# A change to a kernel

A Trainium2 kernel in raw Bass. Each change is traced through the code before it is run; then its result is given, and at the end why.

## The inputs

From the reference program:

~~~python
kernel_name = 'mk_metaformer_d2_conv_nhwc256_r4_8f92ba'
~~~

The reference program's inputs, by name, type and shape:

~~~text
x: float32 [4, 16, 16, 64]
L0_conv_Wq: float32 [64, 64]
L0_conv_Wk: float32 [64, 64]
L0_conv_Wv: float32 [64, 64]
L0_conv_w_lr: float32 [64]
L0_conv_w_forget: float32 [64]
L0_conv_w_eta: float32 [64]
L0_conv_w1_0: float32 [64, 128]
L0_conv_w2_0: float32 [128, 64]
L0_conv_w1_1: float32 [64, 128]
L0_conv_w2_1: float32 [128, 64]
L0_ffn_Wr: float32 [64, 8]
L0_ffn_br: float32 [8]
L0_ffn_ln_g: float32 [8, 64]
L0_ffn_ln_b: float32 [8, 64]
L0_ffn_W1: float32 [8, 64, 256]
L0_ffn_b1: float32 [8, 256]
L0_ffn_W2: float32 [8, 256, 64]
L0_ffn_b2: float32 [8, 64]
L1_conv_w1: float32 [1, 1, 64, 16]
L1_conv_b1: float32 [1, 1, 1, 16]
L1_conv_w2: float32 [3, 3, 64, 16]
L1_conv_b2: float32 [1, 1, 1, 16]
L1_conv_w3: float32 [1, 1, 64, 1]
L1_conv_b3: float32 [1, 1, 1, 1]
L1_ffn_U_i: float32 [64, 64]
L1_ffn_V_i: float32 [64, 64]
L1_ffn_b_i: float32 [64]
L1_ffn_U_f: float32 [64, 64]
L1_ffn_V_f: float32 [64, 64]
L1_ffn_b_f: float32 [64]
L1_ffn_U_c: float32 [64, 64]
L1_ffn_V_c: float32 [64, 64]
L1_ffn_b_c: float32 [64]
L1_ffn_U_o: float32 [64, 64]
L1_ffn_V_o: float32 [64, 64]
L1_ffn_b_o: float32 [64]
~~~

## The kernel

This version passes the check below. Parts that the changes do not touch are left out, as marked.

~~~python
from contextlib import ExitStack
import concourse.bass as bass
from concourse import mybir
import numpy as np
F32 = mybir.dt.float32
ALU = mybir.AluOpType
ACT = mybir.ActivationFunctionType
AX = mybir.AxisListType.X
B, T, C, D = 4, 16, 16, 64
DE = 128
NTOK = B * T * C
NT = NTOK // 128
E, H, HC = 8, 256, 2
W = 16
S = W * W
PADW = W + 2
KAPPA = 0.044715
RT2PI = float(np.sqrt(2.0 / np.pi))
LSTM_UN = 32
FILL, FILL_N = 4, 512
LEAD = 6
AFTER = (8, 14, 10, 4, 0, 20, 4, 28)
BUSY = (10, 4, 4, 2, 2, 0, 5, 5, 4, 0, 4, 2)
MEM_UN = 4
TP = T + MEM_UN
def wide(ap, n):
    return bass.AP(ap.tensor, ap.offset, [*ap.ap, [0, n]])
def mid(ap, n):
    return bass.AP(ap.tensor, ap.offset, [ap.ap[0], [0, n], *ap.ap[1:]])
def build(nc, i_, out):
    with ExitStack() as ctx:
        def sb(name, shape):
            return ctx.enter_context(nc.sbuf_tensor(name, shape, F32))
        names = {}
        def sem(name):
            if name not in names:
                names[name] = ctx.enter_context(nc.semaphore(name))
            return names[name]
        bk = ctx.enter_context(nc.psum_tensor("bk", [128, 8, 512], F32))
        ident = sb("ident", [128, 128])
        wqkv = sb("wqkv", [128, 3 * D])
        wgate = sb("wgate", [128, 3])
# ... lines 43 to 58 left out
        b3 = sb("b3", [128, 1])
        lu = sb("lu", [D + 1, 3, D])
        lv = sb("lv", [D, 3, D])
        notfirst = sb("notfirst", [128, NT * E])
# ... lines 63 to 80 left out
        KK = sb("KK", [128, NT, 2 * D])
        QV = sb("QV", [128, NT, 2 * D])
# ... lines 83 to 89 left out
        mem = sb("mem", [128, 5 * B * 2 * DE])
        def part(base, n, k):
            return mem[:, base:base + n * k].rearrange("p (n k) -> p n k", n=n)
        WB = B * 2 * DE
        P = part(0, B, 2 * DE)
        M = part(WB, B, 2 * DE)
        Me = part(2 * WB, B, 2 * DE)
        Pf = part(3 * WB, B, 2 * DE)
        Q = part(4 * WB, B, 2 * DE)
        w21T = sb("w21T", [128, B, DE])
# ... lines 100 to 119 left out
        FW = sb("FW", [128, 2 * DE])
# ... lines 121 to 123 left out
        XT = KK
        x2A = sb("x2A", [128, NTOK])
        t1T = sb("t1T", [128, NTOK])
        L = sb("L", [128, NT, E])
# ... lines 128 to 140 left out
        yT = [sb(f"yT{n}", [128, NTOK // 2]) for n in range(2)]
        fold = sb("fold", [128, D])
        pick3 = sb("pick3", [128, E])
        halves = QV[:, :, :].rearrange("p n c -> p (n c)")
        W3 = halves[:, 0:NTOK // 2].bitcast(mybir.dt.bfloat16)
        sel = halves[:, NTOK // 2:NTOK].bitcast(mybir.dt.bfloat16)
        rest = KK[:, :, :].rearrange("p n c -> p (n c)")
        c1a = sb("c1a", [D + 1, D + 1])
        c1b = sb("c1b", [D + 1, D + 1])
        xcT = x2A[0:D + 1]
        img = [sb(f"img{n}", [128, PADW, PADW]) for n in range(2)]
        zim = [sb(f"zim{n}", [128, PADW, PADW]) for n in range(2)]
        rz = [sb(f"rz{n}", [128, S]) for n in range(2)]
        sc0 = sb("sc0", [128, NT, D + 1])
        b3n = sb("b3n", [128, 1])
        A3 = part(3 * WB - NT * D, NT, D)
        scanned = part(3 * WB, NT, D + 1)
        prod = part(4 * WB, NT, D + 1)
        t3T = part(0, S + 2 * LSTM_UN, B)[0:D + 1]
        hring = sb("hring", [D + 1, LSTM_UN, B])
        hist = part((S + 2 * LSTM_UN) * B, S + LSTM_UN, B)[0:D]
        lvh = sb("lvh", [D + 1, 3, D])
        gp = sb("gp", [D, B, 3])
        og = sb("og", [D, B])
        cs = [sb(f"cs{n}", [D, B, 3]) for n in range(2)]
        warm = sb("warm", [1, 2])
        idle = ctx.enter_context(nc.sbuf_tensor("idle", [128, 128 + FILL_N], mybir.dt.bfloat16))
        def inner(t):
            return t[:, 1:1 + W, 1:1 + W]
        block = ctx.enter_context(nc.Block())
        @block.sync
        def _(sp):
            sp.dma_start(xs[:, :, :], i_["x"]).then_inc(sem("ld_x"), 16)
            for dst, key, s in ((ident[:, :], "ident", "ld_id"), (wqkv[:, :], "wqkv", "ld_a"), (wgate[:, :], "wgate", "ld_a"),
                                (gaff[:, :], "gaff", "ld_g"), (gsel[:, :, :], "gsel", "ld_g"), (memw[:, :], "memw", "ld_m"),
                                (lng[:, :], "lng", "ld_w1"), (lnb[:, :], "lnb", "ld_w1"), (w1[:, :, :], "w1", "ld_w1"),
                                (w2[:, :, :, :], "w2", "ld_w2"), (b2[:, :], "b2", "ld_w2"),
                                (wr[D:128, :], "wr", "ld_r"), (br[:, :], "br", "ld_r"), (notfirst[:, :], "notfirst", "ld_r"),
                                (c1p[:, :, :], "c1p", "ld_c1"), (c1last[:, :], "c1last", "ld_c1"),
                                (w3[:, :], "w3", "ld_3"), (b3[:, :], "b3", "ld_3"), (cb2[:, :], "cb2", "ld_3"),
                                (lu[:, :, :], "lu", "ld_l"), (lv[:, :, :], "lv", "ld_l"),
                                (cw[:, :, :, :], "cw", "ld_cw")):
                sp.dma_start(dst, i_[key]).then_inc(sem(s), 16)
            sp.wait_ge(sem("x_done"), 1)
            sp.dma_start(out, xs[:, :, :]).then_inc(sem("stored"), 16)
            sp.wait_ge(sem("stored"), 16)
        @block.gpsimd
        def _(pool):
            nc.gpsimd.memset(idle[:, :], 0.0)
            nc.gpsimd.memset(xnT[:, :], 0.0).then_inc(sem("idle"), 1)
            for t in (*kcur, h1T, dT, dh1T):
                nc.gpsimd.memset(t[:, :, :], 0.0)
            nc.gpsimd.memset(M[:, :, :], 0.0)
            nc.gpsimd.memset(gates[:, :, :, :], 0.0)
            nc.gpsimd.memset(lrtok[:, :], 0.0)
            nc.gpsimd.memset(kk[:, :, S:], 0.0)
            nc.gpsimd.memset(vT[:, :, S:], 0.0)
            nc.gpsimd.memset(sc0[:, :, :], 0.0)
            nc.gpsimd.memset(gp[:, :, :], 0.0)
            for t in (*img, *zim):
                nc.gpsimd.memset(t[:, :, :], 0.0)
            nc.gpsimd.memset(qq[:, :], 0.0)
            nc.gpsimd.memset(warm[:, :], 0.0).then_inc(sem("cleared"), 1)
            def prefetch(t, n):
                nc.gpsimd.tensor_copy(kcur[n][:, :, 0:C], kview(kk, t))
                nc.gpsimd.tensor_copy(vcur[n][:, :, :], kview(vT, t))
                nc.gpsimd.tensor_copy(gcur[n][:, :, :], gates[:, :, :, bass.ds(t, 1)].rearrange("p g b o -> p g (b o)"))
                nc.gpsimd.tensor_copy(lrcur[n][:, :], lrtok[:, bass.ds(t, 1)]).then_inc(sem("pre"), 1)
            def kview(tile, t, lo=0):
                return tile[lo:128, :, bass.ds(t * C, C)]
            pool.wait_ge(sem("cleared"), 1)
            pool.wait_ge(sem("gates"), 5)
            pool.wait_ge(sem("kkT_a"), 2)
            pool.wait_ge(sem("kkT_v"), 2)
            prefetch(0, 0)
            with nc.gpsimd.Fori(0, T, MEM_UN) as i:
                for u in range(MEM_UN):
                    t = i + u
                    n = u % 2
                    pool.wait_ge(sem("pre"), t + 1)
                    pool.wait_ge(sem("m_new"), t + 1)
                    nc.gpsimd.tensor_tensor(Me[:, :, :], M[:, :, :], wide(gcur[n][:, 0, :], 2 * DE), ALU.mult)
                    nc.gpsimd.tensor_tensor(Pf[:, :, :], P[:, :, :], wide(gcur[n][:, 1, :], 2 * DE),
                                            ALU.mult).then_inc(sem("decayed"), 1)
                    pool.wait_ge(sem("decayed"), t + 1)
                    nc.gpsimd.tensor_tensor(Q[:, :, :], Pf[:, :, :], Me[:, :, :], ALU.add).then_inc(sem("Q"), 1)
                    prefetch(t + 1, 1 - n)
            pool.wait_ge(sem("pre"), T + 1)
            nc.gpsimd.memset(h1F[0:D, :], 0.0).then_inc(sem("h1F_zeros"), 1)
            nc.gpsimd.memset(w1g[:, :, :], 0.0)
            nc.gpsimd.memset(x2A[:, :], 0.0).then_inc(sem("zeros"), 1)
            pool.wait_ge(sem("zeros"), 1)
            pool.wait_ge(sem("ld_w1"), 48)
            nc.gpsimd.tensor_tensor(w1g[0:D, :, :], w1[0:D, :, :], wide(lng[:, :], H), ALU.mult).then_inc(sem("w1g"), 1)
            pool.wait_ge(sem("f_y"), 2)
            pool.wait_ge(sem("w1g"), 1)
            nc.gpsimd.memset(W3, 0.0).then_inc(sem("zeros3"), 1)
            HU = LSTM_UN // 2
            nc.gpsimd.memset(hring[:, :, :], 0.0).then_inc(sem("h_saved"), HU + 1)
            with nc.gpsimd.Fori(0, S, LSTM_UN) as i:
                for u in (0, HU):
                    pool.wait_ge(sem("h_new"), i + (u + HU + 1))
                    nc.gpsimd.tensor_copy(hist[:, bass.ds(i + u, HU), :], hring[0:D, u:u + HU, :]).then_inc(sem("h_saved"), HU)
        @block.tensor
        def _(pe):
            up = ident[64:128, 64:128]
            def busy(count, bank):
                for _ in range(count):
                    nc.tensor.matmul(bk[:, bank, 0:512], idle[:, 0:128], idle[:, 128:128 + 512], start=True, stop=True)
            def keep_busy(place, bank):
                for _ in range(BUSY[place]):
                    nc.tensor.matmul(bk[:, bank, 0:256], idle[:, 0:128], idle[:, 128:128 + 256], start=True, stop=True)
            pe.wait_ge(sem("idle"), 1)
            busy(AFTER[2], 7)
            pe.wait_ge(sem("ld_id"), 16)
            pe.wait_ge(sem("ln"), 1)
            for n in range(NT):
                ins = nc.tensor.transpose(bk[0:D, n // 4, (n % 4) * 128:(n % 4 + 1) * 128], xn[:, n, :], ident[:, :])
                if n % 4 == 3:
                    ins.then_inc(sem("xnT_ps"), 1)
            pe.wait_ge(sem("ld_a"), 32)
# ... lines 262 to 272 left out
            for n in range(NT):
                ins = nc.tensor.transpose(bk[:, n // 4, (n % 4) * 128:(n % 4 + 1) * 128], KK[:, n, :], ident[:, :])
            ins.then_inc(sem("kkT_ps"), 1)
            pe.wait_ge(sem("QV"), 2)
            for n in range(NT):
                ins = nc.tensor.transpose(bk[:, 4 + n // 4, (n % 4) * 128:(n % 4 + 1) * 128], QV[:, n, :], ident[:, :])
            ins.then_inc(sem("qvT_ps"), 1)
            pe.wait_ge(sem("ld_g"), 32)
# ... lines 281 to 285 left out
            pe.wait_ge(sem("ps_clear"), 1)
            with nc.tensor.Fori(0, T, MEM_UN) as i:
                for u in range(MEM_UN):
                    t1 = i + (u + 1)
# ... lines 290 to 298 left out
                    nc.tensor.transpose(bk[:, 2, 448:448 + D], kc[0:D, :, :].rearrange("p b c -> p (b c)"),
                                        ident[0:D, 0:D]).then_inc(sem("ktok_ps"), 1)
                    keep_busy(1, 0)
                    pe.wait_ge(sem("g0tok"), t1)
                    nc.tensor.transpose(bk[:, 0, 0:128], g0tok[:, :], ident[:, :]).then_inc(sem("g0T_ps"), 1)
                    for b in range(B):
                        ins = nc.tensor.transpose(bk[:, 3, 256 + b * D:256 + (b + 1) * D], P[D:128, b, 0:DE], up)
# ... lines 306 to 314 left out
                    for b in range(B):
                        ins = nc.tensor.transpose(bk[0:D, 4, b * DE:(b + 1) * DE], P[:, b, DE + D:2 * DE], ident[:, :])
                    ins.then_inc(sem("w21T_ps"), 1)
                    keep_busy(3, 7)
# ... lines 319 to 328 left out
                    pe.wait_ge(sem("g1tok"), t1)
                    nc.tensor.transpose(bk[:, 1, 128:256], g1tok[:, :], ident[:, :]).then_inc(sem("g1T_ps"), 1)
                    for b in range(B):
                        ins = nc.tensor.transpose(bk[0:D, 6, b * DE:(b + 1) * DE], P[:, b, DE:DE + D], ident[:, :])
# ... lines 333 to 353 left out
                    def grad21(b):
                        r = slice(32 * b, 32 * b + C)
                        nc.tensor.matmul(bk[:, 4 + b, 192:256], g1tok[r, :], dtok[r, :], start=True, stop=True)
                    grad21(0)
                    pe.wait_ge(sem("da1tok"), t1)
                    nc.tensor.transpose(bk[:, 1, 256:384], da1tok[:, :], ident[:, :]).then_inc(sem("da1T_ps"), 1)
                    grad21(1)
                    grad21(2)
# ... lines 362 to 441 left out
            def up_proj(g):
                for c in range(HC):
                    k = g * HC + c
                    if k >= 4:
                        pe.wait_ge(sem("hT"), k - 3)
                    nc.tensor.matmul(bk[:, 4 + k % 4, :], w1g[:, g % E, c * 128:(c + 1) * 128],
                                     x2A[:, g // E * 512:(g // E + 1) * 512], start=True, stop=True).then_inc(sem("hid_ps"), 1)
            def spread(g):
                if g >= 2:
                    pe.wait_ge(sem("hw"), g - 1)
                nc.tensor.matmul(bk[:, g % 2, :], sel[:, g % E * 128:(g % E + 1) * 128], W3[:, g // E * 512:(g // E + 1) * 512],
                                 start=True, stop=True).then_inc(sem("spread"), 1)
            def down_proj(g):
                hf, e = g // E, g % E
                if e == 0:
                    nc.tensor.matmul(bk[0:D, 2 + hf, :], b2[:, :], W8T[:, hf * 512:(hf + 1) * 512], start=True, stop=False,
                                     skip_group_check=True)
                pe.wait_ge(sem("hw"), g + 1)
                for c in range(HC):
                    ins = nc.tensor.matmul(bk[c * D:(c + 1) * D, 2 + hf, :], w2[:, e, c, :], hT[:, e, c, :],
                                           start=(e == 0 and c == 1), stop=(e == E - 1), skip_group_check=True)
                ins.then_inc(sem("down"), 1)
            def back(hf):
                pe.wait_ge(sem("yT"), hf + 1)
                for j in range(4):
                    ins = nc.tensor.matmul(bk[:, 2 + hf, j * D:(j + 1) * D], yT[hf][:, j * 128:(j + 1) * 128], fold[:, :],
                                           start=True, stop=True)
                ins.then_inc(sem("back"), 1)
# ... lines 470 to 473 left out
            for n in range(NT):
                ins = nc.tensor.transpose(bk[0:E, n // 4, (n % 4) * 128:(n % 4 + 1) * 128], W8[:, n, :], ident[:, :])
            ins.then_inc(sem("W8T_ps"), 1)
            for g in range(3, LEAD):
# ... lines 478 to 494 left out
            for n in range(NT):
                ins = nc.tensor.transpose(bk[0:D, 4 + n // 4, (n % 4) * 128:(n % 4 + 1) * 128], xn[:, n, :], ident[:, :])
                if n % 4 == 3:
                    ins.then_inc(sem("xcT_ps"), 1)
            pe.wait_ge(sem("xcT"), 2)
            for g in range(2):
# ... lines 501 to 503 left out
                ins.then_inc(sem("c1out"), 1)
            def taps(bank, kind, src, first, last):
                for k in range(9):
                    ins = nc.tensor.matmul(bk[:, bank, 0:S], cw[:, kind, k, :], src[:, k // 3:k // 3 + W, k % 3:k % 3 + W],
                                           start=(first and k == 0), stop=(last and k == 8), skip_group_check=True)
                return ins
            busy(AFTER[6], 0)
            pe.wait_ge(sem("ld_cw"), 16)
            pe.wait_ge(sem("img"), 2)
            taps(0, 0, img[0], True, False)
            taps(0, 1, img[1], False, True).then_inc(sem("z_ps"), 1)
            taps(1, 3, img[1], True, False)
            pe.wait_ge(sem("z"), 1)
            taps(0, 2, zim[0], False, True).then_inc(sem("z_ps"), 1)
            pe.wait_ge(sem("z"), 2)
            taps(1, 4, zim[0], False, True).then_inc(sem("z_ps"), 1)
            pe.wait_ge(sem("z"), 3)
            taps(1, 5, zim[1], False, True).then_inc(sem("z_ps"), 1)
            for g in range(2):
                pe.wait_ge(sem("rz"), g + 1)
                for c in range(2):
                    ins = nc.tensor.transpose(bk[:, 2 + g, c * 128:(c + 1) * 128], rz[g][:, c * 128:(c + 1) * 128], ident[:, :])
                ins.then_inc(sem("A3_ps"), 1)
            busy(AFTER[7], 0)
            pe.wait_ge(sem("ln"), 3)
            for n in range(NT):
                ins = nc.tensor.transpose(bk[0:D, 4 + n // 4, (n % 4) * 128:(n % 4 + 1) * 128], xn[:, n, :], ident[:, :])
                if n % 4 == 3:
                    ins.then_inc(sem("t3T_ps"), 1)
            pe.wait_ge(sem("ld_l"), 32)
            pe.wait_ge(sem("t3T"), 3)
            HU = LSTM_UN // 2
            def inputs_part(par, t):
                for g in range(3):
                    nc.tensor.matmul(bk[0:D, 3 * par + g, 0:HU * B], lu[:, g, :], t3T[:, bass.ds(t, HU), :] if not isinstance(t, int)
                                     else t3T[:, t:t + HU, :], start=True, stop=False, skip_group_check=True)
            inputs_part(0, 0)
            pe.wait_ge(sem("h_saved"), HU + 1)
            with nc.tensor.Fori(0, S, LSTM_UN) as i:
                for u in range(LSTM_UN):
                    for _ in range(FILL):
                        nc.tensor.matmul(bk[:, 7, 0:FILL_N], idle[:, 0:128], idle[:, 128:128 + FILL_N], start=True, stop=True)
                    pe.wait_ge(sem("h_new"), i + (u + 1))
                    for g in range(3):
                        nc.tensor.matmul(bk[0:D, 3 * (u // HU) + g, (u % HU) * B:(u % HU + 1) * B], lvh[:, g, :],
                                         hring[:, (u - 1) % LSTM_UN, :], start=False, stop=True,
                                         skip_group_check=True).then_inc(sem(f"gate{g}_ps"), 1)
                    if u == 1:
                        inputs_part(1, i + HU)
                    if u == HU + 1:
                        inputs_part(0, i + 2 * HU)
            pe.wait_ge(sem("h_saved"), S + HU + 1)
            for n in range(NT):
                b, c = n // 2, n % 2
                ins = nc.tensor.transpose(bk[:, 7, n * D:(n + 1) * D], hist[:, c * 128:(c + 1) * 128, b], ident[0:D, 0:D])
            ins.then_inc(sem("hs_ps"), 1)
        @block.scalar
        def _(act):
            def table(f):
                nc.scalar.activation(warm[:, 0:1], warm[:, 1:2], f)
            def root(n):
                act.wait_ge(sem("var"), n)
                nc.scalar.activation(sd[:, :], rs[:, :], ACT.Sqrt).then_inc(sem("std"), 1)
            act.wait_ge(sem("cleared"), 1)
            table(ACT.Sqrt)
            root(1)
            for n in range(2):
                act.wait_ge(sem("xnT_ps"), n + 1)
                nc.scalar.copy(xnT[0:D, n * 512:(n + 1) * 512], bk[0:D, n, :]).then_inc(sem("xnT"), 1)
            act.wait_ge(sem("qkv_ps"), 4)
            qkv = bk[:, 4:8, 0:384].rearrange("p k (n c) -> p k n c", n=2)
            nc.scalar.activation(qksq[:, :, :].rearrange("p (k n) c -> p k n c", n=2), qkv[:, :, :, 0:2 * D],
                                 ACT.Square).then_inc(sem("qksq"), 1)
# ... lines 577 to 580 left out
            for n in range(2):
                act.wait_ge(sem("glog"), n + 1)
                nc.scalar.activation(gS[:, n * 512:(n + 1) * 512], bk[0:3, 2 + n, :], ACT.Tanh, scale=0.5).then_inc(sem("gS"), 1)
            act.wait_ge(sem("kkT_ps"), 1)
            nc.scalar.copy(kk[:, 0:2, 0:S], bk[:, 0, :].rearrange("p (b s) -> p b s", b=2)).then_inc(sem("kkT_a"), 1)
# ... lines 586 to 588 left out
            def tokens(t):
                return t.rearrange("p (b c) -> p b c", b=B)[:, :, 0:C]
            with nc.scalar.Fori(0, T, MEM_UN) as i:
                for u in range(MEM_UN):
                    t1 = i + (u + 1)
# ... lines 594 to 597 left out
                    act.wait_ge(sem("ktok_ps"), t1)
                    nc.scalar.activation(ktok[:, :], bk[:, 2, 448:448 + D], ACT.Copy, scale=lr).then_inc(sem("ktok"), 1)
                    act.wait_ge(sem("g0T_ps"), t1)
                    nc.scalar.copy(g0T[:, :, :], tokens(bk[:, 0, 0:128])).then_inc(sem("g0T"), 1)
                    act.wait_ge(sem("w11T_ps"), t1)
                    nc.scalar.copy(w11T[:, :, :].rearrange("p b e -> p (b e)"), bk[:, 3, 256:512]).then_inc(sem("w11T"), 1)
                    act.wait_ge(sem("a0u"), t1)
                    nc.scalar.activation(a0t[:, :], a0u[:, :], ACT.Tanh, scale=RT2PI * KAPPA).then_inc(sem("a0t"), 1)
                    act.wait_ge(sem("a0t"), t1)
                    nc.scalar.activation(a0s[:, :], a0t[:, :], ACT.Square).then_inc(sem("a0tq"), 1)
# ... lines 608 to 614 left out
                    act.wait_ge(sem("h1tok_ps"), t1)
                    nc.scalar.activation(h1tok[:, :], bk[:, 0, 128:128 + D], ACT.Copy, scale=lr).then_inc(sem("h1tok"), 1)
                    act.wait_ge(sem("a1u"), t1)
                    nc.scalar.activation(a1t[:, :], a1u[:, :], ACT.Tanh, scale=RT2PI * KAPPA).then_inc(sem("a1t"), 1)
                    act.wait_ge(sem("a1t"), t1)
                    nc.scalar.activation(a1s[:, :], a1t[:, :], ACT.Square).then_inc(sem("a1tq"), 1)
                    act.wait_ge(sem("w20T_ps"), t1)
                    nc.scalar.mul(w20T[64:128, :, :].rearrange("p b e -> p (b e)"), bk[0:D, 6, :], 0.5).then_inc(sem("w20T"), 1)
                    act.wait_ge(sem("dtok_ps"), t1)
                    nc.scalar.activation(dtok[:, :], bk[:, 0, 192:192 + D], ACT.Copy, scale=lr).then_inc(sem("dtok"), 1)
                    act.wait_ge(sem("da1T_ps"), t1)
                    nc.scalar.copy(da1T[:, :, :], tokens(bk[:, 1, 256:384])).then_inc(sem("da1T"), 1)
                    act.wait_ge(sem("dh1tok_ps"), t1)
                    nc.scalar.activation(dh1tok[:, :], bk[:, 0, 256:256 + D], ACT.Copy, scale=lr).then_inc(sem("dh1tok"), 1)
            for n in range(2):
                act.wait_ge(sem("f_a0"), n + 1)
# ... lines 631 to 648 left out
            def gelus(g):
                if g >= E:
                    act.wait_ge(sem("down"), g - E + 1)
                for c in range(HC):
                    act.wait_ge(sem("hid_ps"), g * HC + c + 1)
                    nc.scalar.activation(hT[:, g % E, c, :], bk[:, 4 + (g * HC + c) % 4, :], ACT.Gelu).then_inc(sem("hT"), 1)
            act.wait_ge(sem("md"), 1)
            nc.scalar.activation(p1[:, :], md[:, :], ACT.Tanh, scale=0.5).then_inc(sem("p12"), 1)
            for g in range(3):
                gelus(g)
# ... lines 659 to 661 left out
            for g in range(3, 2 * E):
                gelus(g)
            table(ACT.Sqrt)
            root(4)
            for n in range(2):
                act.wait_ge(sem("xcT_ps"), n + 1)
                nc.scalar.copy(xcT[0:D, n * 512:(n + 1) * 512], bk[0:D, 4 + n, :]).then_inc(sem("xcT"), 1)
            for g in range(2):
                act.wait_ge(sem("c1out"), g + 1)
                nc.scalar.activation(inner(img[g]), bk[:, 2 + g, 0:S].rearrange("p (y x) -> p y x", x=W), ACT.Relu).then_inc(sem("img"), 1)
            act.wait_ge(sem("ld_3"), 48)
            act.wait_ge(sem("z"), 2)
            nc.scalar.activation(rz[0][:, :], bk[:, 0, 0:S], ACT.Relu, bias=cb2[:, 0:1]).then_inc(sem("rz"), 1)
            act.wait_ge(sem("z_ps"), 4)
            nc.scalar.activation(rz[1][:, :], bk[:, 1, 0:S], ACT.Relu, bias=cb2[:, 0:1]).then_inc(sem("rz"), 1)
            root(5)
            table(ACT.Tanh)
            act.wait_ge(sem("rec_init"), 1)
            HU = LSTM_UN // 2
            with nc.scalar.Fori(0, S, LSTM_UN) as i:
                for u in range(LSTM_UN):
                    t1 = i + (u + 1)
                    cols = slice((u % HU) * B, (u % HU + 1) * B)
                    bank = 3 * (u // HU)
                    act.wait_ge(sem("gate0_ps"), t1)
                    nc.scalar.activation(gp[:, :, 0:2], wide(bk[0:D, bank, cols], 2), ACT.Tanh)
                    act.wait_ge(sem("gate1_ps"), t1)
                    nc.scalar.activation(bk[0:D, 6, 1:3 * B:3], bk[0:D, bank + 1, cols], ACT.Tanh, scale=0.5).then_inc(sem("in_gate"), 1)
                    act.wait_ge(sem("gate2_ps"), t1)
                    nc.scalar.activation(og[:, :], bk[0:D, bank + 2, cols], ACT.Tanh, scale=0.5)
                    act.wait_ge(sem("c_new"), t1)
                    nc.scalar.activation(bk[0:D, 6, 16:16 + B], cs[u % 2][:, :, 2], ACT.Tanh, scale=0.5).then_inc(sem("tanh_c"), 1)
        @block.vector
        def _(dve):
            links, norms = [0], [0]
            def link(ins):
                links[0] += 1
                ins.then_inc(sem("dve"), 1)
                dve.wait_ge(sem("dve"), links[0])
            def newton(y, v, tmp):
                link(nc.vector.tensor_tensor(tmp, y, y, ALU.mult))
                link(nc.vector.scalar_tensor_tensor(tmp, tmp, -0.5, v, ALU.mult, ALU.mult))
                link(nc.vector.scalar_tensor_tensor(y, tmp, 1.5, y, ALU.add, ALU.mult))
            def rstd():
                norms[0] += 1
                dve.wait_ge(sem("std"), norms[0])
                link(nc.vector.reciprocal(sd[:, :], sd[:, :]))
                newton(sd[:, :], rs[:, :], nt[:, 0:NT])
            def norm(src, dst, eps, signal):
                for n in range(NT):
# ... lines 712 to 716 left out
                nc.vector.tensor_scalar(rs[:, :], mv[:, :, 1], eps, None, ALU.add).then_inc(sem("var"), 1)
                nc.vector.tensor_tensor(xc[:, :, :], src, wide(mv[:, :, 0], D), ALU.subtract)
                rstd()
                ins = nc.vector.tensor_tensor(dst, xc[:, :, :], wide(sd[:, :], D), ALU.mult)
                if signal:
                    ins.then_inc(sem(signal), 1)
                return ins
            dve.wait_ge(sem("ld_x"), 16)
            norm(xs[:, :, :], xn[:, :, :], 1e-6, "ln")
# ... lines 726 to 734 left out
            def unit(dst, a):
                return nc.vector.tensor_tensor(dst.rearrange("p (k n) c -> p k n c", n=2), qkv[:, :, :, a * D:(a + 1) * D],
                                               wide(qkr[:, :, a].rearrange("p (k n) -> p k n", n=2), D), ALU.mult)
            unit(KK[:, :, 0:D], 1)
            unit(KK[:, :, D:2 * D], 1).then_inc(sem("KK"), 1)
# ... lines 740 to 753 left out
            for b in range(B):
                r = slice(32 * b, 32 * b + 32)
                nc.vector.tensor_copy(lrtok[r, 0:T], gates[r, 2, b, 0:T]).then_inc(sem("gates"), 1)
            dve.wait_ge(sem("kkT_a"), 2)
            nc.vector.memset(bk[:, 1:4:2, 0:DE], 0.0)
            nc.vector.memset(bk[:, 2, 2 * C * B:512 - D], 0.0).then_inc(sem("ps_clear"), 1)
            nc.vector.memset(og[:, :], 0.0).then_inc(sem("p2_new"), 1)
            nc.vector.memset(a0x[:, :], 0.0).then_inc(sem("m_new"), 1)
            with nc.vector.Fori(0, T, MEM_UN) as i:
                for u in range(MEM_UN):
                    t1 = i + (u + 1)
# ... lines 765 to 823 left out
            rstd()
            nc.vector.tensor_tensor(XT[:, :, 0:D], XT[:, :, D:2 * D], wide(sd[:, :], D), ALU.mult).then_inc(sem("XT"), 1)
            for n in range(2):
                dve.wait_ge(sem("XT_ps"), n + 1)
# ... lines 828 to 830 left out
            def first_max(src, m, pick):
                link(nc.vector.tensor_reduce(m[:, :], src[:, :, :], AX, ALU.max))
                link(nc.vector.tensor_tensor(eq[:, :, :], src[:, :, :], wide(m[:, :], E), ALU.is_equal))
                flat = "p n e -> p (n e)"
                link(nc.vector.tensor_tensor_scan(cum[:, :, :].rearrange(flat), notfirst[:, :], eq[:, :, :].rearrange(flat),
                                                  0.0, ALU.mult, ALU.add))
                link(nc.vector.scalar_tensor_tensor(pick[:, :, :], cum[:, :, :], 1.0, eq[:, :, :], ALU.is_equal, ALU.mult))
# ... lines 838 to 843 left out
            link(nc.vector.tensor_scalar(p1[:, :], p1[:, :], 0.5, 0.5, ALU.mult, ALU.add))
            link(nc.vector.tensor_tensor(pick1[:, :, :], pick1[:, :, :], wide(p1[:, :], E), ALU.mult))
            link(nc.vector.tensor_tensor(pick2[:, :, :], pick2[:, :, :], wide(p2[:, :], E), ALU.mult))
            nc.vector.tensor_tensor(W8[:, :, :], pick1[:, :, :], pick2[:, :, :], ALU.add).then_inc(sem("W8"), 1)
            nc.vector.tensor_tensor(fold[:, :], ident[:, 0:D], ident[:, D:2 * D], ALU.add)
            link(nc.vector.tensor_tensor(pick3[:, :], ident[:, 0:E], ident[:, 32:32 + E], ALU.add))
            link(nc.vector.tensor_tensor(pick3[:, :], pick3[:, :], ident[:, 64:64 + E], ALU.add))
            nc.vector.tensor_copy(sel.rearrange("p (e m) -> p e m", e=E), wide(pick3[:, :], 128)).then_inc(sem("sel"), 1)
            nc.vector.memset(t3T[D:D + 1, :, :], 1.0).then_inc(sem("t3T"), 1)
            dve.wait_ge(sem("ld_l"), 32)
            nc.vector.memset(lvh[D:D + 1, :, :], 0.0)
            nc.vector.tensor_scalar(lvh[0:D, :, :], lv[:, :, :], 0.5, None, ALU.mult)
            dve.wait_ge(sem("ld_3"), 48)
            nc.vector.tensor_scalar(b3n[:, :], b3[:, :], -1.0, None, ALU.mult)
            dve.wait_ge(sem("zeros3"), 1)
            def split(n):
                cols = slice(n * 512, (n + 1) * 512)
                dve.wait_ge(sem("W8T"), n + 1)
                link(nc.vector.tensor_copy(W3[0:E, cols], W8T[:, cols]))
                link(nc.vector.tensor_tensor(rest[32:32 + E, cols], W8T[:, cols], W3[0:E, cols], ALU.subtract))
                link(nc.vector.tensor_copy(W3[32:32 + E, cols], rest[32:32 + E, cols]))
                nc.vector.tensor_tensor(W3[64:64 + E, cols], rest[32:32 + E, cols], W3[32:32 + E, cols],
                                        ALU.subtract).then_inc(sem("W3"), 1)
            split(0)
            def add_back(hf):
                dve.wait_ge(sem("back"), hf + 1)
                link(nc.vector.tensor_tensor(xs[:, 4 * hf:4 * hf + 4, :], xs[:, 4 * hf:4 * hf + 4, :],
                                             bk[:, 2 + hf, 0:4 * D].rearrange("p (n d) -> p n d", n=4), ALU.add))
# ... lines 872 to 886 left out
            nc.vector.tensor_tensor(xs[:, :, :], xs[:, :, :], xn[:, :, :], ALU.add)
            for k, (need, bank) in enumerate(((1, 0), (2, 0), (3, 1))):
                dve.wait_ge(sem("z_ps"), need)
                nc.vector.tensor_scalar(inner(zim[bank]), bk[:, bank, 0:S].rearrange("p (y x) -> p y x", x=W), cb2[:, 0:1], None,
                                        ALU.add).then_inc(sem("z"), 1)
            for g in range(2):
                dve.wait_ge(sem("A3_ps"), g + 1)
                for c in range(2):
                    ins = nc.vector.tensor_copy(A3[:, c::2, 32 * g:32 * g + 32],
                                                bk[:, 2 + g, c * 128:(c + 1) * 128].rearrange("p (q o) -> p q o", q=B))
                link(ins)
            link(nc.vector.tensor_tensor(prod[:, :, 1:D + 1], A3[:, :, :], mid(w3[:, :], NT), ALU.mult))
            link(nc.vector.tensor_reduce(st[:, :], prod[:, :, 1:D + 1], AX, ALU.add))
            link(nc.vector.tensor_scalar(prod[:, :, 0:1], wide(st[:, :], 1), -1.0, b3n[:, 0:1], ALU.mult, ALU.add))
            link(nc.vector.tensor_tensor_scan(scanned[:, :, :].rearrange("p n d -> p (n d)"), sc0[:, :, :].rearrange("p n d -> p (n d)"),
                                              prod[:, :, :].rearrange("p n d -> p (n d)"), 0.0, ALU.mult, ALU.subtract))
            link(nc.vector.tensor_tensor(xs[:, :, :], xs[:, :, :], scanned[:, :, 0:D], ALU.add))
            norm(xs[:, :, :], xn[:, :, :], 1e-5, "ln")
            for n in range(2):
                dve.wait_ge(sem("t3T_ps"), n + 1)
                for c in range(2):
                    ins = nc.vector.tensor_copy(
                        t3T[0:D, c * 128:(c + 1) * 128, 2 * n:2 * n + 2].rearrange("p s b -> p b s"),
                        bk[0:D, 4 + n, :].rearrange("p (b c s) -> p b c s", b=2, c=2)[:, :, c, :])
                ins.then_inc(sem("t3T"), 1)
            link(nc.vector.memset(bk[0:D, 6, 0:32], 0.0))
            nc.vector.memset(bk[0:D, 6, 2:3 * B:3], 1.0).then_inc(sem("rec_init"), 1)
            nc.vector.memset(og[:, :], 0.0).then_inc(sem("h_new"), 1)
            HU = LSTM_UN // 2
            flat3 = "p b k -> p (b k)"
            with nc.vector.Fori(0, S, LSTM_UN) as i:
                for u in range(LSTM_UN):
                    t1 = i + (u + 1)
                    c_t = cs[u % 2]
                    if u % HU == 0:
                        dve.wait_ge(sem("h_saved"), i + (u + 1))
                    dve.wait_ge(sem("in_gate"), t1)
                    nc.vector.tensor_tensor_scan(c_t[:, :, :].rearrange(flat3), bk[0:D, 6, 0:3 * B], gp[:, :, :].rearrange(flat3),
                                                 0.0, ALU.mult, ALU.add).then_inc(sem("c_new"), 1)
                    dve.wait_ge(sem("tanh_c"), t1)
                    nc.vector.scalar_tensor_tensor(hring[0:D, u, :], og[:, :], 1.0, bk[0:D, 6, 16:16 + B],
                                                   ALU.add, ALU.mult).then_inc(sem("h_new"), 1)
                    dve.wait_ge(sem("h_new"), i + (u + 2))
                    nc.vector.scalar_tensor_tensor(gp[:, :, 2], hring[0:D, u, :], 0.5, c_t[:, :, 2], ALU.mult, ALU.mult).then_inc(sem("hc"), 1)
                    dve.wait_ge(sem("hc"), t1)
            dve.wait_ge(sem("hs_ps"), 1)
            nc.vector.scalar_tensor_tensor(xs[:, :, :], bk[:, 7, :].rearrange("p (n d) -> p n d", n=NT), 0.5, xs[:, :, :],
                                           ALU.mult, ALU.add).then_inc(sem("x_done"), 1)
def layouts(a):
    f = np.float32
    x = np.asarray(a["x"], f)
    o = {"x": np.ascontiguousarray(x.reshape(NT, 128, D).transpose(1, 0, 2))}
    o["ident"] = np.eye(128, dtype=f)
    pad = ((0, 128 - D), (0, 0))
    o["wqkv"] = np.pad(np.concatenate([a["L0_conv_Wq"], a["L0_conv_Wk"], a["L0_conv_Wv"]], axis=1), pad)
    o["wgate"] = np.pad(np.stack([a["L0_conv_w_eta"], a["L0_conv_w_forget"], a["L0_conv_w_lr"]], axis=1), pad)
    lr = -0.1 * 2.0 / (C * D)
    o["gaff"] = np.array([[0.5 / C, 0.5], [-0.5 / C, 0.5], [lr * 0.5 / C, lr * 0.5]], f)
    o["gsel"] = np.repeat(np.eye(3, dtype=f)[:, :, None], 128, axis=2)
    o["memw"] = np.concatenate([np.concatenate([a["L0_conv_w1_0"], a["L0_conv_w1_1"]], axis=0),
                                a["L0_conv_w2_0"], a["L0_conv_w2_1"]], axis=1)
    o["wr"] = np.asarray(a["L0_ffn_Wr"])
    o["br"] = np.repeat(np.asarray(a["L0_ffn_br"])[None, :], 128, axis=0)
# ... lines 950 to 979 left out
    o["cb2"] = np.tile(np.asarray(a["L1_conv_b2"]).reshape(16), 8)[:, None]
    o["w3"] = np.repeat(np.asarray(a["L1_conv_w3"]).reshape(1, D), 128, axis=0)
    o["b3"] = np.repeat(np.asarray(a["L1_conv_b3"]).reshape(1, 1), 128, axis=0)
    o["lu"] = np.stack([np.concatenate([a["L1_ffn_U_" + g], np.asarray(a["L1_ffn_b_" + g])[None]], axis=0) for g in "cio"], axis=1)
    o["lv"] = np.stack([np.asarray(a["L1_ffn_V_" + g]) for g in "cio"], axis=1)
    return {k: np.ascontiguousarray(v) for k, v in o.items()}
def kernel(**inputs):
    import concourse.bacc as _bacc
    from concourse.bass_utils import run_bass_kernel_spmd as _run
    nc = _bacc.Bacc("TRN2", target_bir_lowering=False, num_devices=1)
    arrays, aps = {}, {}
    for name, v in layouts(inputs).items():
        arrays[f"in_{name}"] = v
        aps[name] = nc.dram_tensor(f"in_{name}", v.shape, mybir.dt.from_np(v.dtype), kind="ExternalInput").ap()
    out = nc.dram_tensor("out", (128, NT, D), F32, kind="ExternalOutput").ap()
    build(nc, aps, out)
    r = _run(nc, [arrays], core_ids=[0])
    got = r.results[0]["out"]
    return np.ascontiguousarray(got.transpose(1, 0, 2)).reshape(B, T, C, D)
~~~

## The check

Each version is built for the chip and then run in the instruction-level simulator with its race detector on. The run must end, and the outputs must be finite and agree with the reference within bounds. A version can fail by a data race, a semaphore race, a deadlock, NaN or inf, wrong values, a read of memory that it has not written, or a refusal by the build. The simulator fills memory that was never written with NaN and refuses most reads of bytes that still belong to an earlier tile.

## Change 1, to the kernel above

~~~diff
--- before.py
+++ after.py
@@ -16,8 +16,8 @@
 PADW = W + 2
 KAPPA = 0.044715
 RT2PI = float(np.sqrt(2.0 / np.pi))
-LSTM_UN = 32
-FILL, FILL_N = 4, 512
+CH = 16
+FILL, FILL_N = 3, 512
 LEAD = 6
 AFTER = (8, 14, 10, 4, 0, 20, 4, 28)
 BUSY = (10, 4, 4, 2, 2, 0, 5, 5, 4, 0, 4, 2)
@@ -156,13 +156,12 @@
         A3 = part(3 * WB - NT * D, NT, D)
         scanned = part(3 * WB, NT, D + 1)
         prod = part(4 * WB, NT, D + 1)
-        t3T = part(0, S + 2 * LSTM_UN, B)[0:D + 1]
-        hring = sb("hring", [D + 1, LSTM_UN, B])
-        hist = part((S + 2 * LSTM_UN) * B, S + LSTM_UN, B)[0:D]
+        t3T = part(0, S, B)[0:D + 1]
+        hist = part(S * B, S + 1, B)[0:D + 1]
         lvh = sb("lvh", [D + 1, 3, D])
         gp = sb("gp", [D, B, 3])
         og = sb("og", [D, B])
-        cs = [sb(f"cs{n}", [D, B, 3]) for n in range(2)]
+        cs = bk[0:D, 6, 32:32 + 6 * B].rearrange("p (n b k) -> p n b k", n=2, b=B)
         warm = sb("warm", [1, 2])
         idle = ctx.enter_context(nc.sbuf_tensor("idle", [128, 128 + FILL_N], mybir.dt.bfloat16))
         def inner(t):
@@ -235,12 +234,7 @@
             pool.wait_ge(sem("f_y"), 2)
             pool.wait_ge(sem("w1g"), 1)
             nc.gpsimd.memset(W3, 0.0).then_inc(sem("zeros3"), 1)
-            HU = LSTM_UN // 2
-            nc.gpsimd.memset(hring[:, :, :], 0.0).then_inc(sem("h_saved"), HU + 1)
-            with nc.gpsimd.Fori(0, S, LSTM_UN) as i:
-                for u in (0, HU):
-                    pool.wait_ge(sem("h_new"), i + (u + HU + 1))
-                    nc.gpsimd.tensor_copy(hist[:, bass.ds(i + u, HU), :], hring[0:D, u:u + HU, :]).then_inc(sem("h_saved"), HU)
+            nc.gpsimd.memset(hist[:, :, :], 0.0).then_inc(sem("h_zeros"), 1)
         @block.tensor
         def _(pe):
             up = ident[64:128, 64:128]
@@ -532,30 +526,34 @@
                     ins.then_inc(sem("t3T_ps"), 1)
             pe.wait_ge(sem("ld_l"), 32)
             pe.wait_ge(sem("t3T"), 3)
-            HU = LSTM_UN // 2
-            def inputs_part(par, t):
-                for g in range(3):
-                    nc.tensor.matmul(bk[0:D, 3 * par + g, 0:HU * B], lu[:, g, :], t3T[:, bass.ds(t, HU), :] if not isinstance(t, int)
-                                     else t3T[:, t:t + HU, :], start=True, stop=False, skip_group_check=True)
-            inputs_part(0, 0)
-            pe.wait_ge(sem("h_saved"), HU + 1)
-            with nc.tensor.Fori(0, S, LSTM_UN) as i:
-                for u in range(LSTM_UN):
-                    for _ in range(FILL):
-                        nc.tensor.matmul(bk[:, 7, 0:FILL_N], idle[:, 0:128], idle[:, 128:128 + FILL_N], start=True, stop=True)
-                    pe.wait_ge(sem("h_new"), i + (u + 1))
-                    for g in range(3):
-                        nc.tensor.matmul(bk[0:D, 3 * (u // HU) + g, (u % HU) * B:(u % HU + 1) * B], lvh[:, g, :],
-                                         hring[:, (u - 1) % LSTM_UN, :], start=False, stop=True,
-                                         skip_group_check=True).then_inc(sem(f"gate{g}_ps"), 1)
-                    if u == 1:
-                        inputs_part(1, i + HU)
-                    if u == HU + 1:
-                        inputs_part(0, i + 2 * HU)
-            pe.wait_ge(sem("h_saved"), S + HU + 1)
+            gate_at = ((0, 0), (0, D), (1, 0))
+            def inputs_part(chunk, g):
+                k, row = gate_at[g]
+                nc.tensor.matmul(bk[row:row + D, 2 * (chunk % 2) + k, 0:CH * B], lu[:, g, :], t3T[:, chunk * CH:(chunk + 1) * CH, :],
+                                 start=True, stop=False, skip_group_check=True)
+            def recurrent(s, g):
+                k, row = gate_at[g]
+                c = s % CH * B
+                return nc.tensor.matmul(bk[row:row + D, 2 * (s // CH % 2) + k, c:c + B], lvh[:, g, :], hist[:, s, :],
+                                        start=False, stop=True, skip_group_check=True)
+            for g in range(3):
+                inputs_part(0, g)
+            pe.wait_ge(sem("h_zeros"), 1)
+            for s in range(S):
+                pe.wait_ge(sem("h_new"), s + 1)
+                recurrent(s, 0)
+                recurrent(s, 1).then_inc(sem("gates_ig"), 1)
+                recurrent(s, 2).then_inc(sem("gate_o"), 1)
+                fills = FILL
+                if 2 <= s % CH < 5 and s // CH + 1 < S // CH:
+                    inputs_part(s // CH + 1, s % CH - 2)
+                    fills -= 1
+                for _ in range(fills if s + 1 < S else 0):
+                    nc.tensor.matmul(bk[0:D, 5, 0:FILL_N], idle[:, 0:D], idle[:, 128:128 + FILL_N], start=True, stop=True)
+            pe.wait_ge(sem("h_new"), S + 1)
             for n in range(NT):
                 b, c = n // 2, n % 2
-                ins = nc.tensor.transpose(bk[:, 7, n * D:(n + 1) * D], hist[:, c * 128:(c + 1) * 128, b], ident[0:D, 0:D])
+                ins = nc.tensor.transpose(bk[:, 7, n * D:(n + 1) * D], hist[0:D, 1 + c * 128:1 + (c + 1) * 128, b], ident[0:D, 0:D])
             ins.then_inc(sem("hs_ps"), 1)
         @block.scalar
         def _(act):
@@ -677,20 +675,16 @@
             root(5)
             table(ACT.Tanh)
             act.wait_ge(sem("rec_init"), 1)
-            HU = LSTM_UN // 2
-            with nc.scalar.Fori(0, S, LSTM_UN) as i:
-                for u in range(LSTM_UN):
-                    t1 = i + (u + 1)
-                    cols = slice((u % HU) * B, (u % HU + 1) * B)
-                    bank = 3 * (u // HU)
-                    act.wait_ge(sem("gate0_ps"), t1)
-                    nc.scalar.activation(gp[:, :, 0:2], wide(bk[0:D, bank, cols], 2), ACT.Tanh)
-                    act.wait_ge(sem("gate1_ps"), t1)
-                    nc.scalar.activation(bk[0:D, 6, 1:3 * B:3], bk[0:D, bank + 1, cols], ACT.Tanh, scale=0.5).then_inc(sem("in_gate"), 1)
-                    act.wait_ge(sem("gate2_ps"), t1)
-                    nc.scalar.activation(og[:, :], bk[0:D, bank + 2, cols], ACT.Tanh, scale=0.5)
-                    act.wait_ge(sem("c_new"), t1)
-                    nc.scalar.activation(bk[0:D, 6, 16:16 + B], cs[u % 2][:, :, 2], ACT.Tanh, scale=0.5).then_inc(sem("tanh_c"), 1)
+            for s in range(S):
+                cols = slice(s % CH * B, (s % CH + 1) * B)
+                bank = 2 * (s // CH % 2)
+                act.wait_ge(sem("gates_ig"), s + 1)
+                nc.scalar.activation(gp[:, :, 0:2], wide(bk[0:D, bank, cols], 2), ACT.Tanh)
+                nc.scalar.activation(bk[0:D, 6, 1:3 * B:3], bk[D:2 * D, bank, cols], ACT.Tanh, scale=0.5).then_inc(sem("in_gate"), 1)
+                act.wait_ge(sem("gate_o"), s + 1)
+                nc.scalar.activation(og[:, :], bk[0:D, bank + 1, cols], ACT.Tanh, scale=0.5)
+                act.wait_ge(sem("c_new"), s + 1)
+                nc.scalar.activation(bk[0:D, 6, 16:16 + B], cs[:, s % 2, :, 2], ACT.Tanh, scale=0.5).then_inc(sem("tanh_c"), 1)
         @block.vector
         def _(dve):
             links, norms = [0], [0]
@@ -909,26 +903,24 @@
                         t3T[0:D, c * 128:(c + 1) * 128, 2 * n:2 * n + 2].rearrange("p s b -> p b s"),
                         bk[0:D, 4 + n, :].rearrange("p (b c s) -> p b c s", b=2, c=2)[:, :, c, :])
                 ins.then_inc(sem("t3T"), 1)
-            link(nc.vector.memset(bk[0:D, 6, 0:32], 0.0))
+            link(nc.vector.memset(bk[0:D, 6, 0:64], 0.0))
             nc.vector.memset(bk[0:D, 6, 2:3 * B:3], 1.0).then_inc(sem("rec_init"), 1)
             nc.vector.memset(og[:, :], 0.0).then_inc(sem("h_new"), 1)
-            HU = LSTM_UN // 2
             flat3 = "p b k -> p (b k)"
-            with nc.vector.Fori(0, S, LSTM_UN) as i:
-                for u in range(LSTM_UN):
-                    t1 = i + (u + 1)
-                    c_t = cs[u % 2]
-                    if u % HU == 0:
-                        dve.wait_ge(sem("h_saved"), i + (u + 1))
-                    dve.wait_ge(sem("in_gate"), t1)
-                    nc.vector.tensor_tensor_scan(c_t[:, :, :].rearrange(flat3), bk[0:D, 6, 0:3 * B], gp[:, :, :].rearrange(flat3),
-                                                 0.0, ALU.mult, ALU.add).then_inc(sem("c_new"), 1)
-                    dve.wait_ge(sem("tanh_c"), t1)
-                    nc.vector.scalar_tensor_tensor(hring[0:D, u, :], og[:, :], 1.0, bk[0:D, 6, 16:16 + B],
-                                                   ALU.add, ALU.mult).then_inc(sem("h_new"), 1)
-                    dve.wait_ge(sem("h_new"), i + (u + 2))
-                    nc.vector.scalar_tensor_tensor(gp[:, :, 2], hring[0:D, u, :], 0.5, c_t[:, :, 2], ALU.mult, ALU.mult).then_inc(sem("hc"), 1)
-                    dve.wait_ge(sem("hc"), t1)
+            for s in range(S):
+                c_t = cs[:, s % 2, :, :]
+                dve.wait_ge(sem("in_gate"), s + 1)
+                if s:
+                    dve.wait_ge(sem("hc"), s)
+                nc.vector.tensor_tensor_scan(c_t.rearrange(flat3), bk[0:D, 6, 0:3 * B], gp[:, :, :].rearrange(flat3),
+                                             0.0, ALU.mult, ALU.add).then_inc(sem("c_new"), 1)
+                dve.wait_ge(sem("tanh_c"), s + 1)
+                nc.vector.scalar_tensor_tensor(hist[0:D, s + 1, :], og[:, :], 1.0, bk[0:D, 6, 16:16 + B],
+                                               ALU.add, ALU.mult).then_inc(sem("h_new"), 1)
+                if s + 1 < S:
+                    dve.wait_ge(sem("h_new"), s + 2)
+                    nc.vector.scalar_tensor_tensor(gp[:, :, 2], hist[0:D, s + 1, :], 0.5, c_t[:, :, 2], ALU.mult,
+                                                   ALU.mult).then_inc(sem("hc"), 1)
             dve.wait_ge(sem("hs_ps"), 1)
             nc.vector.scalar_tensor_tensor(xs[:, :, :], bk[:, 7, :].rearrange("p (n d) -> p n d", n=NT), 0.5, xs[:, :, :],
                                            ALU.mult, ALU.add).then_inc(sem("x_done"), 1)
~~~

### Trace

1. The diff, hunk by hunk.
- Constants: `LSTM_UN` goes, `CH = 16`, `FILL` 4 to 3.
- Buffers: `t3T` is `mem` columns 0..1023; `hist` is columns 1024..2051 with 65 partitions; `hring` goes; `cs` moves from SBUF to PSUM bank 6, columns 32..55.
- Pool: the ring copy loop and `h_saved` go; one memset of `hist` raises `h_zeros`.
- PE: unrolled loop; gates c and i share bank 0 or 2 (partitions 0..63 and 64..127), gate o takes bank 1 or 3; new `gates_ig`, `gate_o`; fills move to `bk[0:D, 5]`; final transposes read `hist` shifted by 1.
- ACT: unrolled, reads the new gate places and `cs` in PSUM.
- DVE: memset widens to 64 columns; unrolled; h goes to `hist[0:D, s + 1, :]`; the `hc` wait moves in front of the next scan.

2. Layout. `WB` = 4·2·128 = 1024. `hist` holds 257·4 = 1028 columns from 1024, ending at 2051. `A3` starts at 3072 − 512 = 2560, so it is clear. `hist` overlaps `M` (1024..2047) and four columns of `Me` (2048..2051). `cs` has 24 columns, viewed as 2×4×3, inside `memset(bk[0:D, 6, 0:64])`. The last `inputs_part` has chunk 15, slice 240:256, within the shortened `t3T`.

3. Does the new `hist` memset race with the last users of `M` and `Me`? Pool's own reads and writes at t = 15 are closed by `pool.wait_ge(sem("decayed"), t + 1)`, and the `Q` add precedes the prefetch whose last copy raises `pre`, awaited at T + 1 = 17. The memset also stands behind `pool.wait_ge(sem("f_y"), 2)`. The DVE lines that write `M` and the lines that raise `f_y` are left out. In the printed ACT code the `f_a0` waits come after the memory loop. No printed access to these columns falls after that wait, except those through `hist`.

4. Who writes `hist` before each read? `recurrent(s, g)` reads `hist[:, s, :]`, 65 rows. Row 64 and slot 0 come from the memset, ordered by `pe.wait_ge(sem("h_zeros"), 1)`. Slot s ≥ 1 is written by DVE step s − 1, which brings `h_new` to s + 1 (the `og` memset gives 1); PE waits s + 1. DVE lost its `h_saved` wait: could its write of slot 1 race the memset? It follows `tanh_c` 1, `c_new` 1, `in_gate` 1, `gates_ig` 1, whose matmul follows `h_zeros`. The chain orders it.

5. Counts. `gates_ig`, `gate_o`, `in_gate`, `c_new`, `tanh_c` each reach s + 1 at step s, 256 at s = 255. `h_new` ends at 257 = S + 1, the final PE wait. `hc` is raised for s = 0..254, 255 times; the wait at s = 255 needs 255. Each has one producing engine inside the loop. No cycle: PE s, ACT gates, DVE scan, ACT tanh, DVE h, PE s + 1. The final transposes read slots 1..256 of 257, outputs of steps 0..255.

6. Accumulation bits with two gates in one bank. `inputs_part(0, 0)` with `start=True` writes partitions 0..63, `inputs_part(0, 1)` partitions 64..127. The Trainium skill, "PSUM — Partial Sum Buffer", states that `first_mm` clears bits over the bank only on the quadrants written, and that groups in different quadrants are independent. So gate i's start leaves gate c's bits set, and `recurrent` with `start=False` adds onto columns 0..63. Partition 64 is a legal column position; K = 65 matches `lu` and `t3T`, `lvh` and `hist`.

7. Bank reuse. At s = 2, 3, 4 chunk 1 goes to banks 2, 2, 3 while ACT reads banks 0, 1. At s = 18 chunk 2, gate c, overwrites bank 0; ACT last read it at s = 15, and PE has waited `h_new` ≥ 19, behind `tanh_c` 18. At s = 242..244, 15 + 1 < 16 is false, so nothing more is issued. `recurrent(s + 1)` writes the bank ACT read at s only after `h_new` s + 2, behind `tanh_c` s + 1. `recurrent(s, 2)` writes bank + 1 while ACT reads bank + 0: distinct.

8. One wait now covers two gates. `gates_ig` rides on `recurrent(s, 1)`; does it cover gate c? The Trainium skill, "PSUM — Partial Sum Buffer", states that matmuls start and complete in program order, so yes. ACT reads partitions 64..127 and writes 0..63 of bank 6; the same shift appears in `nc.scalar.mul(w20T[64:128...], bk[0:D, 6, :], 0.5)`, and each operand takes its partitions from its own dim 0.

9. Fills and bank 7. Bank 5 was last read by DVE's `t3T` copies; PE waits `t3T` ≥ 3 first. Nothing else uses bank 5 afterwards. Shapes: `idle[:, 0:D]` gives M = 64, N = 512. Bank 7 is now written only by the final transposes.

10. Bank 6 now holds `cs`: do ACT and DVE meet there, partitions 0..63? Per step: ACT writes columns 1, 4, 7, 10 (`in_gate`); DVE scan waits for it, reads 0..11, writes 32..43 or 44..55; ACT waits `c_new`, reads `cs`, writes 16..19; DVE waits `tanh_c`, reads 16..19, raises `h_new`. All alternating. Then DVE's last instruction reads `c_t[:, :, 2]`, now in bank 6, and raises `hc`. For s = 0: DVE reads columns 34, 37, 40, 43 after `h_new` 2. At the same `h_new` 2, PE issues `recurrent(1, 0..1)`, `gates_ig` reaches 2, and ACT writes `bk[0:D, 6, 1:3 * B:3]`. The ACT loop waits only on `gates_ig`, `gate_o`, `c_new`; only DVE waits on `hc`. Nothing orders ACT's write against DVE's read. The bytes differ, but the Trainium skill, "PSUM — Partial Sum Buffer", states that two engines on one bank and quadrant collide even on disjoint columns. Before the change this DVE instruction touched only SBUF. The pair recurs for s = 0..254. DVE normally finishes first by timing, which is no ordering.

11. Remaining operands. The scan has one PSUM input and an fp32 PSUM output; the `gp[:, :, 2]` update has one PSUM tensor input, so the one-input limit holds. `gp[:, :, 2]` is written by DVE and read by the next scan after `hc` ≥ s. ACT's write to `gp[:, :, 0:2]` at s + 1 follows `h_new` s + 2, after the scan that read it, and its bytes differ from DVE's column 2 in SBUF. `cs` slot s % 2 is rewritten at s + 2, after `hc` s + 1.

12. Weighing. Counts, bounds, initialisation, accumulation bits and values hold, and no build rule is broken by a printed line. The one fault is step 10: DVE's read of `cs` in bank 6 is unordered against ACT's next input-gate write to the same bank and quadrants, first between s = 0 and s = 1. The missing order is present on every schedule, though an actual overlap in time is only possible and the values would otherwise be right. The forecast is a PSUM bank conflict reported as a data race.

Verdict before the run: it fails with a data race (chance of passing: 30 in 100).

### Result

The version failed with a data race.

~~~text
PsumBankConflict: PSUM bank conflict (core 0): Activation WRITE(bk) and the earlier DVE READ(bk) both use PSUM bank 6, partitions 0-31, and nothing orders them: the earlier instruction is DVE instruction #482 and engine Activation is only synchronized with DVE instructions through #481.
Prior Instruction I-5625 : DVE TensorScalarPtr wait:S[h_new]>=2 out=[dt.float32@gp_set+2:[[12, 64], [3, 4]]] in=[dt.float32@mem_set+1028:[[5120, 64], [1, 4]], 0.5, dt.float32@bk_set+3106:[[4096, 64], [3, 4]]] op0=AluOpType.mult reverse0=False op1=AluOpType.mult reverse1=False apply_transpose=False is_tensor_scalar_addr=False is_scalar_tensor_tensor=True is_tensor_tensor_scan=False negate_second_output=False  update:S[hc]++1
Current Instruction I-3328 : ACT Activation out=[dt.float32@bk_set+3073:[[4096, 64], [3, 4]]] in=[dt.float32@bk_set+262148:[[4096, 64], [1, 4]], 0, 0.5, 0] func=ActivationFunctionType.Tanh  update:S[in_gate]++1
~~~

## Trying a fix

Step 10 found it: I-5625, DVE's gp update, reads bank 6 at 3106 = 3072 + 34, in cs; I-3328, ACT's next input gate, writes 3073. ACT knows DVE only through #481, the h_new producer. Before that write, ACT must wait for hc.

~~~diff
--- before.py
+++ after.py
@@ -681,4 +681,6 @@
                 act.wait_ge(sem("gates_ig"), s + 1)
                 nc.scalar.activation(gp[:, :, 0:2], wide(bk[0:D, bank, cols], 2), ACT.Tanh)
+                if s:
+                    act.wait_ge(sem("hc"), s)
                 nc.scalar.activation(bk[0:D, 6, 1:3 * B:3], bk[D:2 * D, bank, cols], ACT.Tanh, scale=0.5).then_inc(sem("in_gate"), 1)
                 act.wait_ge(sem("gate_o"), s + 1)
~~~

At step s the count s is raised by DVE's step s - 1 read of cs, so ACT's bank 6 write now follows it. At s = 255 the wait needs 255, exactly what is raised. That DVE instruction needs nothing from ACT's step s, so no cycle forms, and the next hc increment follows in_gate s + 1. What remains is a fault hidden at a later step, such as a chunk change, which the trace's counts make unlikely. Chance of passing: 90 in 100.

The patched version passed the check.

The run confirms that the `hc` wait orders the reported pair, and no second fault showed; the patched version was not run on a chip. It cures the fault, and gives up the overlap of ACT's two sigmoid gates with DVE's `gp` update. The try's "ACT must wait for hc" is too strong: `cs` could instead leave bank 6, for SBUF or for bank 4, idle after the `t3T` copies.

## Why change 1 failed

The rule is the one on the PSUM page that step 10 names: two engines on one bank and quadrant need an order, even on disjoint columns. In the original kernel both instructions stood, but `cs` was in SBUF.

By that page a chip is harmed whenever the two overlap in time: status 1004 and mostly wrong data for DVE's read; a write that collides only with a read, as ACT's does here, landed intact.

The trace in hindsight. Step 10 decided it, with the pair and the s = 0 to 1 boundary that the message reports. Its remark that DVE normally finishes first was not timed.

Step 9 is false as worded: "Bank 7 is now written only by the final transposes". That holds within the LSTM phase; earlier, `busy(AFTER[2], 7)`, `keep_busy(3, 7)` and `up_proj` write it.

Step 3 rested on left-out lines (DVE's writes of `M`, the raising of `f_y`), and step 8 leaned partly on the existing `w20T` shift, which it calls the same although that line goes the other way, from partitions 0..63 to 64..127. The patched version keeps the `hist` memset, the input gate's shift and the shared gate bank, which settles them for the simulator only. No second fault was named.

To carry over. When a tile moves from SBUF into a PSUM bank that another engine also uses, list every instruction touching that bank and quadrant, including old readers of the moved tile, and find a semaphore chain for each cross-engine pair. A wait made by the reading engine on its own semaphore does not order the other engine, and disjoint columns do not help.
